# A change to a kernel

A Trainium2 kernel in Tile for eight cores. Each change is traced through the code before it is run; then its result is given, and at the end why.

## The inputs

From the reference program:

~~~python
kernel_name = 'mk_flamingo_gated_d1_seqx_r8_33a254'
~~~

The reference program's inputs, by name, type and shape, before any split over the cores:

~~~text
x: bfloat16 [16, 128, 256]
ctx_2048: bfloat16 [16, 128, 256]
g_xattn: bfloat16 [1]
g_ffn: bfloat16 [1]
L0_xattn_ssm_kernel: bfloat16 [16, 256]
L0_xattn_D: bfloat16 [16]
L0_ffn_Wg: bfloat16 [256, 8]
L0_ffn_W1: bfloat16 [8, 256, 352]
L0_ffn_W3: bfloat16 [8, 256, 352]
L0_ffn_W2: bfloat16 [8, 352, 256]
L0_ffn_sw1: bfloat16 [256, 352]
L0_ffn_sw3: bfloat16 [256, 352]
L0_ffn_sw2: bfloat16 [352, 256]
~~~

## The kernel

This version passes the check below.

~~~python
import numpy as np
import ml_dtypes
from concourse import mybir, bass
G = [list(range(8))]
BF = mybir.dt.bfloat16
HF = mybir.dt.float16
F32 = mybir.dt.float32
F32R = mybir.dt.float32r
U16 = mybir.dt.uint16
U32 = mybir.dt.uint32
ALU = mybir.AluOpType
ACT = mybir.ActivationFunctionType
AX = mybir.AxisListType
ET = mybir.EngineType
EPS = 1e-5
EIGHT = ("core_a", "core_b", "hbm")
def input_shard_spec():
    return {
        "x": (None, EIGHT, None),
        "ctx_2048": (None, EIGHT, None),
        "L0_xattn_ssm_kernel": (EIGHT, None),
        "L0_xattn_D": (EIGHT,),
        "L0_ffn_W1": (EIGHT, None, None),
        "L0_ffn_W3": (EIGHT, None, None),
        "L0_ffn_W2": (EIGHT, None, None),
    }
def kernel(tc, ins, outs):
    nc = tc.nc
    out = outs[0]
    X, C = ins["x"], ins["ctx_2048"]
    V, A, P, T, S = nc.vector, nc.scalar, nc.gpsimd, nc.tensor, nc.sync
    p = np.arange(128)
    b_, j_ = p // 8, p % 8
    before = (b_[:, None] < b_[None, :]).astype(np.float32)
    same = (b_[:, None] == b_[None, :]).astype(np.float32)
    within = same * (j_[:, None] < j_[None, :])
    bfc = np.concatenate([before, same, within - same], 1)
    iok = np.broadcast_to(np.repeat(np.arange(1, 257), 16)[None, :], (128, 4096))
    slot_base = np.broadcast_to((256.0 * np.arange(8) + 1)[None, :, None], (128, 8, 2)).reshape(128, 16)
    reset = np.ones((128, 8, 16), np.float32)
    reset[:, :, 0] = 0
    iotap = 128.0 * np.arange(16)[None, :] + p[:, None] + 1.0
    f32c = np.concatenate([iotap, slot_base, reset.reshape(128, 128)], 1).astype(np.float32)
    c_bf = nc.inline_tensor(bfc.astype(ml_dtypes.bfloat16), name="c_bf")
    c_iok = nc.inline_tensor(iok[0:1].astype(np.float16), name="c_iok")
    c_f = nc.inline_tensor(f32c, name="c_f")
    with (
        tc.sbuf_pool(name="sb", bufs=1) as sb,
        tc.sbuf_pool(name="zp", bufs=3) as zp,
        tc.psum_pool(name="pst", bufs=2) as pst,
        tc.psum_pool(name="psa", bufs=1) as psa,
        tc.manual_schedule(engines={ET.PE, ET.DVE, ET.Activation, ET.Pool, ET.SP}),
    ):
        psy_cm = tc.psum_pool(name="psy", bufs=2)
        psy = psy_cm.__enter__()
        def tile(shape, dt, name):
            return sb.tile(shape, dt, name=name)
        kpad = tile([1, 384], BF, "kpad")
        cc_t = tile([128, 2, 256], BF, "cc_t")
        xx_t = tile([128, 2, 256], BF, "xx_t")
        D_bf = tile([128, 2], BF, "D_bf")
        g_bf = tile([128, 2], BF, "g_bf")
        toep = tile([128, 2, 256], BF, "toep")
        K = ins["L0_xattn_ssm_kernel"]
        onesf = tile([128, 128], F32, "onesf")
        warm = tile([128, 256], BF, "warm")
        V.memset(warm[:], 1.0)
        V.memset(kpad[:, 0:128], 0.0)
        k1 = K[1:2, :]
        S.dma_start(out=toep[:, 1, :], in_=bass.AP(k1.tensor, k1.offset - 127, [[1, 128], [1, 256]]))
        S.dma_start(out=xx_t[:, 1, :], in_=X[:, 8:16, :])
        S.dma_start(out=cc_t[:, 1, :], in_=C[:, 8:16, :])
        S.dma_start(out=kpad[:, 128:384], in_=K[0:1, :])
        S.dma_start(out=D_bf[:], in_=ins["L0_xattn_D"][:].unsqueeze(0).broadcast_to([128, 2]))
        S.dma_start(out=g_bf[:, 0:1], in_=ins["g_xattn"][:].unsqueeze(0).broadcast_to([128, 1]))
        S.dma_start(out=cc_t[:, 0, :], in_=C[:, 0:8, :])
        S.dma_start(out=xx_t[:, 0, :], in_=X[:, 0:8, :])
        pre = tile([1, 8], F32, "pre")
        V.memset(onesf[:], 1.0)
        A.activation(pre[:], onesf[0:1, 0:8], ACT.Exp)
        kb = kpad[:, 128:384]
        S.dma_start(out=toep[:, 0, :], in_=bass.AP(kb.tensor, kb.offset - 127, [list(kb.ap[0]), [1, 128], [1, 256]]))
        S.dma_start(out=g_bf[:, 1:2], in_=ins["g_ffn"][:].unsqueeze(0).broadcast_to([128, 1]))
        wg = tile([128, 2, 8], BF, "wg")
        S.dma_start(out=wg[:], in_=ins["L0_ffn_Wg"].rearrange("(c p) e -> p c e", p=128))
        cbf = tile([128, 384], BF, "cbf")
        S.dma_start(out=cbf[:], in_=c_bf[:, :])
        bef, sam, wms = cbf[:, 0:128], cbf[:, 128:256], cbf[:, 256:384]
        cf = tile([128, 160], F32, "cf")
        S.dma_start(out=cf[:], in_=c_f[:, :])
        iotap_t, slotb, rst = cf[:, 0:16], cf[:, 16:32].rearrange("p (e h) -> p e h", e=8), cf[:, 32:160]
        def wload(w1, w3, w2, nm):
            a = tile([128, 2, 352], BF, nm + "1")
            b = tile([128, 2, 352], BF, nm + "3")
            c = tile([128, 3, 256], BF, nm + "2")
            S.dma_start(out=a[:], in_=w1.rearrange("(c p) f -> p c f", p=128))
            S.dma_start(out=b[:], in_=w3.rearrange("(c p) f -> p c f", p=128))
            S.dma_start(out=c[:, 0:2, :], in_=w2[0:256, :].rearrange("(c p) f -> p c f", p=128))
            S.dma_start(out=c[0:96, 2, :], in_=w2[256:352, :])
            return a, b, c
        sw = wload(ins["L0_ffn_sw1"][:, :], ins["L0_ffn_sw3"][:, :], ins["L0_ffn_sw2"][:, :], "s")
        iok_t = tile([128, 256, 16], HF, "iok_t")
        S.dma_start(out=iok_t[:].rearrange("p s k -> p (s k)"), in_=c_iok[0:1, :].broadcast_to([128, 4096]))
        ew = wload(ins["L0_ffn_W1"][0], ins["L0_ffn_W3"][0], ins["L0_ffn_W2"][0], "e")
        xn = tile([128, 2, 256], BF, "xn")
        xn_all = tile([128, 8, 2, 256], BF, "xn_all")
        msk = tile([128, 2, 8], BF, "msk")
        msk_all = tile([128, 8, 2, 8], BF, "msk_all")
        oe = tile([128, 2, 256], BF, "oe")
        oe_all = tile([128, 8, 2, 256], BF, "oe_all")
        fin = [tile([128, 256], BF, f"fin{h}") for h in range(2)]
        fin_all = [tile([128, 8, 256], BF, f"fin_all{h}") for h in range(2)]
        I_bf = tile([128, 128], BF, "I_bf")
        I_f = tile([128, 128], F32, "I_f")
        J_bf = tile([128, 128], BF, "J_bf")
        up = tile([128, 128], BF, "up")
        mhalf = tile([128, 2], F32, "mhalf")
        i8 = tile([128, 8], U32, "i8")
        def select(t, pattern, base, mult, op, init, fill):
            V.memset(t[:], init)
            P.affine_select(out=t[:], in_=t[:], pattern=pattern, base=base, channel_multiplier=mult, compare_op=op, fill=fill)
        select(I_bf, [[-1, 128]], 0, 1, ALU.not_equal, 0.0, 1.0)
        select(up, [[1, 128]], -127, 1, ALU.is_ge, 1.0, 0.0)
        select(J_bf, [[1, 128]], -127, 1, ALU.not_equal, 0.0, 1.0)
        select(I_f, [[-1, 128]], 0, 1, ALU.not_equal, 0.0, 1.0)
        P.memset(mhalf[:], -0.5)
        P.iota(i8[:], pattern=[[1, 8]], base=0, channel_multiplier=0)
        pid = V.partition_id()
        dump = [None]
        def heat(n, cols=256):
            for _ in range(n):
                T.matmul(dump[0][:, 0:cols], warm[:, 0:128], warm[:, 0:cols], start=True, stop=True)
        def new_dump(pool, tag):
            dump[0] = pool.tile([128, 256], F32, name="dump", tag=tag)
        new_dump(psa, "acc0")
        H = (1, 0)
        cx = [tile([128, 2, 16, 12], BF, f"cx{h}") for h in range(2)]
        ch = [tile([128, 2, 16, 8], BF, f"ch{h}") for h in range(2)]
        cl = [tile([128, 2, 16, 8], BF, f"cl{h}") for h in range(2)]
        qx = [tile([128, 2, 16, 16], F32, f"qx{h}") for h in range(2)]
        def c_transposes(h):
            pt = pst.tile([128, 2, 128], BF, name="pt", tag="pt")
            for lc in range(2):
                T.transpose(pt[:, lc, :], cc_t[:, h, lc * 128:lc * 128 + 128], I_bf[:])
            s = pt[:].rearrange("p c (b j) -> p (c b) j", j=8)
            d = cx[h][:].rearrange("p c b k -> p (c b) k")
            A.copy(d[:, :, 4:12], s)
            A.copy(d[:, :, 0:4], s[:, :, 4:8])
        def c_split(h):
            c = cx[h][:].rearrange("p c b k -> p (c b) k")[:, :, 4:12]
            f = lambda t: t[:].rearrange("p c b j -> p (c b) j")
            V.tensor_scalar(out=f(ch[h]).bitcast(U16), in0=c.bitcast(U16), scalar1=0xFFF0, scalar2=None, op0=ALU.bitwise_and)
            V.tensor_tensor(out=f(cl[h]), in0=c, in1=f(ch[h]), op=ALU.subtract)
        kvt = [[[tile([128, 784], F32R, f"kv{h}{lc}{u}") for u in range(2)] for lc in range(2)] for h in range(2)]
        def kv(eng, h, lc, u):
            c = cx[h][:, lc]
            o = kvt[h][lc][u]
            c4 = c[:, :, 4:12]
            s = (ch if u == 0 else cl)[h][:, lc]
            def win(off, step, n):
                return bass.AP(c4.tensor, c4.offset + off, [list(c4.ap[0]), [step, n], [12, 16], [1, 8]])
            eng.tensor_tensor(out=o[:, 0:256].rearrange("p (s b i) -> p s b i", s=2, b=16), in0=win(0, -4, 2),
                              in1=s.unsqueeze(1).broadcast_to([128, 2, 16, 8]), op=ALU.mult)
            eng.tensor_tensor(out=o[:, 256:784].rearrange("p (d b i) -> p d b i", d=3, b=16)[:, :, :, 0:8], in0=win(-1, -1, 3),
                              in1=s.unsqueeze(1).broadcast_to([128, 3, 16, 8]), op=ALU.mult)
        def dup(h, lc, u):
            o = kvt[h][lc][u][:, 256:784].rearrange("p (g i) -> p g i", i=11)
            A.copy(o[:, :, 8:11], o[:, :, 0:3])
        tt = tile([128, 2, 256], F32R, "tt")
        tl = tile([128, 2, 128], F32R, "tl")
        tm = tile([128, 2, 128], BF, "tm")
        DI = tile([128, 2, 128], BF, "DI")
        tg = tile([128, 2], F32, "tg")
        qs = tile([128, 2, 6], F32, "qs")
        qmv = tile([128, 2, 2], F32, "qmv")
        qve = tile([128, 2], F32, "qve")
        qrs = tile([128, 2], F32, "qrs")
        qn = tile([128, 2, 256], F32, "qn")
        def toep_mask(h):
            V.tensor_tensor(out=tm[:, h, :], in0=toep[:, h, 0:128], in1=up[:], op=ALU.mult)
        def toep_mm(h, tp, part):
            if part == 0:
                T.matmul(tp[:, 128:256], J_bf[:], toep[:, h, 128:256], start=True, stop=True)
                T.matmul(tp[:, 0:128], J_bf[:], tm[:, h, :], start=True, stop=False)
            else:
                T.matmul(tp[:, 0:128], I_bf[:], DI[:, h, :], start=False, stop=True)
                A.copy(tt[:, h, :], tp[:])
        def toep_lo(h, tp):
            V.tensor_tensor(out=tl[:, h, :], in0=tp[:, 0:128], in1=tt[:, h, 0:128].bitcast(F32), op=ALU.subtract)
        def qstats(h):
            V.bn_aggr(qmv[:, h, :], qs[:, h, :])
            V.tensor_scalar(out=qve[:, h:h + 1], in0=qmv[:, h, 1:2], scalar1=EPS, scalar2=None, op0=ALU.add)
            P.tensor_tensor(out=qrs[:, h:h + 1], in0=qve[:, h:h + 1], in1=mhalf[:, 0:1], op=ALU.pow)
        def qnorm(h):
            V.tensor_scalar(out=qrs[:, h:h + 1], in0=qrs[:, h:h + 1], scalar1=tg[:, 0:1], scalar2=None, op0=ALU.mult)
            V.tensor_scalar(out=qn[:, h, :], in0=xx_t[:, h, :], scalar1=qmv[:, h, 0:1], scalar2=qrs[:, h:h + 1], op0=ALU.subtract, op1=ALU.mult)
        def q_transposes(h):
            pt = pst.tile([128, 2, 128], F32, name="ptq", tag="pt")
            for lc in range(2):
                T.transpose(pt[:, lc, :], qn[:, h, lc * 128:lc * 128 + 128], I_f[:])
            d = qx[h][:].rearrange("p c b k -> p (c b) k")
            s = pt[:].rearrange("p c (b j) -> p (c b) j", j=8)
            A.copy(d[:, :, 4:12], s)
            d0, s4 = d[:, :, 0:4], s[:, :, 4:8]
            A.copy(bass.AP(d0.tensor, d0.offset, [list(d0.ap[0]), [16, 32], [12, 2], [1, 4]]),
                   bass.AP(s4.tensor, s4.offset, [list(s4.ap[0]), [8, 32], [-4, 2], [1, 4]]))
        def conv_passes(h, lc):
            m, s, l = tt[:, h, 0:128], tt[:, h, 128:256], tl[:, h, :]
            if lc == 0:
                return [(m, kvt[h][0][0]), (l, kvt[h][0][0]), (m, kvt[h][0][1])]
            return [(s, kvt[h][0][0]), (s, kvt[h][0][1]), (m, kvt[h][1][0]), (l, kvt[h][1][0]), (m, kvt[h][1][1])]
        def conv_tile():
            return psy.tile([128, 4, 256], F32, name="y", tag="y")
        def conv_pass(y, w, k, first, last):
            T.matmul(y[:].rearrange("p s k -> p (s k)")[:, 0:432], w, k[:, 0:432], start=first, stop=last)
            T.matmul(y[:, 2:4, 0:176], w, k[:, 432:784].rearrange("p (d i) -> p d i", d=2), start=first, stop=last)
        def conv(h, lc):
            y = conv_tile()
            ps = conv_passes(h, lc)
            for n, (w, k) in enumerate(ps):
                conv_pass(y, w, k, n == 0, n == len(ps) - 1)
            return y
        def z_mults(h, lc, y):
            z = zp.tile([128, 8, 128], F32, name="z", tag="z")
            q = qx[h][:, lc]
            q0 = q[:, :, 4:12]
            def qv(off, step, n):
                return bass.AP(q0.tensor, q0.offset + off, [list(q0.ap[0]), [step, n], [16, 16], [1, 8]])
            zz = lambda a, b: z[:, a:b].rearrange("p s (b j) -> p s b j", j=8)
            V.tensor_tensor(out=zz(0, 2), in0=y[:, 0, :].rearrange("p (s b j) -> p s b j", s=2, b=16), in1=qv(0, -4, 2), op=ALU.mult)
            y1 = y[:, 1, 0:176]
            def yv(off, step):
                return bass.AP(y1.tensor, y1.offset + off, [list(y1.ap[0]), [step, 3], [11, 16], [1, 8]])
            V.tensor_tensor(out=zz(2, 5), in0=yv(0, 256), in1=qv(-1, -1, 3), op=ALU.mult)
            V.tensor_tensor(out=zz(5, 8), in0=yv(1, 257), in1=qv(1, 1, 3), op=ALU.mult)
            return z
        def z_sum(h, lc, z):
            px = psa.tile([128, 128], F32, name=f"px{h}{lc}", tag=f"acc{lc}")
            o = px[:]
            T.matmul(o, I_bf[:], xx_t[:, h, lc * 128:lc * 128 + 128], start=True, stop=False)
            for i in range(8):
                T.matmul(o, z[:, i, :], I_f[:], is_transpose=True, start=False, stop=(i == 7))
            return px
        x1 = tile([128, 2, 256], F32, "x1")
        x1T = tile([128, 2, 2, 128], F32, "x1T")
        xs = tile([128, 2, 2, 6], F32, "xs")
        gate = tile([128, 2], F32, "gate")
        wgc = tile([128, 2, 8], F32, "wgc")
        wgf = tile([128, 2, 8], F32, "wgf")
        def half_done(h, lc, px):
            sl = slice(lc * 128, lc * 128 + 128)
            A.copy(x1[:, h, sl], px[:])
            V.bn_stats(xs[:, h, lc, :], x1[:, h, sl])
        def half_logits(h, lc):
            sl = slice(lc * 128, lc * 128 + 128)
            pt = pst.tile([128, 128], F32, name="ptx", tag="pt")
            T.transpose(pt[:], x1[:, h, sl], I_f[:])
            A.copy(x1T[:, h, lc, :], pt[:])
        def norm(h):
            mv = tile([128, 2], F32, f"nmv{h}")
            rs = tile([128, 1], F32, f"nrs{h}")
            V.bn_aggr(mv[:], xs[:, h])
            V.tensor_scalar(out=mv[:, 1:2], in0=mv[:, 1:2], scalar1=EPS, scalar2=None, op0=ALU.add)
            P.tensor_tensor(out=rs[:], in0=mv[:, 1:2], in1=mhalf[:, 0:1], op=ALU.pow)
            return mv, rs
        def act_norm(o, src, mean, rs, nm):
            nmr = tile([128, 1], F32, nm)
            V.tensor_scalar(out=nmr[:], in0=mean, scalar1=rs, scalar2=-1.0, op0=ALU.mult, op1=ALU.mult)
            A.activation(o, src, ACT.Identity, bias=nmr[:], scale=rs)
        def norm2(h, mv, rs):
            V.tensor_scalar(out=xn[:, h, :], in0=x1[:, h, :], scalar1=mv[:, 0:1], scalar2=rs[:], op0=ALU.subtract, op1=ALU.mult)
        def logit_mm(h, lc, pl):
            T.matmul(pl[:], x1T[:, h, lc, :], wgc[:, lc, :], start=(lc == 0), stop=(lc == 1))
        def route(h, pl):
            lmax = tile([128, 8], F32, f"lmax{h}")
            idx = tile([128, 8], U32, f"idx{h}")
            V.max(lmax[:], pl[:])
            V.max_index(idx[:], lmax[:], pl[:])
            V.tensor_tensor(out=msk[:, h, :], in0=i8[:], in1=idx[:, 0:1].broadcast_to([128, 8]), op=ALU.is_equal)
            return lmax
        def gates(h, pl, lmax, rs):
            nm = tile([128, 1], F32, f"nm{h}")
            ex = tile([128, 8], F32, f"ex{h}")
            se = tile([128, 1], F32, f"se{h}")
            V.tensor_scalar(out=nm[:], in0=lmax[:, 0:1], scalar1=rs[:], scalar2=-1.0, op0=ALU.mult, op1=ALU.mult)
            A.activation(ex[:], pl[:], ACT.Exp, bias=nm[:], scale=rs[:], accum_out=se[:])
            return se
        def gates2(h, se):
            V.reciprocal(gate[:, h:h + 1], se[:])
            V.tensor_scalar(out=gate[:, h:h + 1], in0=gate[:, h:h + 1], scalar1=tg[:, 1:2], scalar2=None, op0=ALU.mult)
        with tc.collective(replica_groups=G, shared_outs=[xn_all[:], msk_all[:], oe_all[:], fin_all[0][:], fin_all[1][:]], sems=8) as cc:
            def send_xn(h, sem):
                cc.remote_dma_broadcast_einops(xn_all[:, :, h, :], xn[:, h, :], remote_sem=cc.sems[sem], repeat="R p f -> S p R f")
            def send_mask(h, sem):
                cc.remote_dma_broadcast_einops(msk_all[:, :, h, :], msk[:, h, :], remote_sem=cc.sems[sem], repeat="R p f -> S p R f")
            tp1 = pst.tile([128, 256], F32, name="tp", tag="pt")
            heat(9)
            toep_mask(1)
            V.bn_stats(qs[:, 1, :], xx_t[:, 1, :])
            qstats(1)
            toep_mm(1, tp1, 0)
            heat(4)
            c_transposes(1)
            c_split(1)
            P.tensor_tensor(out=DI[:], in0=I_bf[:].unsqueeze(1).broadcast_to([128, 2, 128]), in1=D_bf[:].unsqueeze(2).broadcast_to([128, 2, 128]), op=ALU.mult)
            A.activation(tg[:, 0:1], g_bf[:, 0:1], ACT.Tanh)
            kv(P, 1, 0, 1)
            heat(5)
            toep_mm(1, tp1, 1)
            kv(V, 1, 0, 0)
            qnorm(1)
            dup(1, 0, 0)
            heat(3)
            y10 = conv_tile()
            (p0, p1, p2) = conv_passes(1, 0)
            c_transposes(0)
            conv_pass(y10, *p0, True, False)
            q_transposes(1)
            toep_lo(1, tp1)
            dup(1, 0, 1)
            kv(V, 1, 1, 0)
            kv(P, 1, 1, 1)
            conv_pass(y10, *p1, False, False)
            conv_pass(y10, *p2, False, True)
            dup(1, 1, 0)
            c_split(0)
            toep_mask(0)
            tp0 = pst.tile([128, 256], F32, name="tp", tag="pt")
            toep_mm(0, tp0, 0)
            toep_mm(0, tp0, 1)
            dup(1, 1, 1)
            z10 = z_mults(1, 0, y10)
            y11 = conv(1, 1)
            kv(P, 0, 0, 1)
            V.bn_stats(qs[:, 0, :], xx_t[:, 0, :])
            toep_lo(0, tp0)
            qstats(0)
            kv(V, 0, 0, 0)
            dup(0, 0, 1)
            px = z_sum(1, 0, z10)
            A.copy(x1[:, 1, 0:128], px[:])
            dup(0, 0, 0)
            kv(P, 0, 1, 0)
            kv(P, 0, 1, 1)
            y00 = conv(0, 0)
            V.tensor_scalar(out=qrs[:, 0:1], in0=qrs[:, 0:1], scalar1=tg[:, 0:1], scalar2=None, op0=ALU.mult)
            act_norm(qn[:, 0, :], xx_t[:, 0, :], qmv[:, 0, 0:1], qrs[:, 0:1], "qnm")
            z11 = z_mults(1, 1, y11)
            half_logits(1, 0)
            q_transposes(0)
            V.bn_stats(xs[:, 1, 0, :], x1[:, 1, 0:128])
            px = z_sum(1, 1, z11)
            dup(0, 1, 0)
            half_done(1, 1, px)
            dup(0, 1, 1)
            y01 = conv(0, 1)
            z00 = z_mults(0, 0, y00)
            mv1, rs1 = norm(1)
            A.copy(wgf[:], wg[:])
            pw = pst.tile([128, 8], F32, name="pw", tag="pt")
            half_logits(1, 1)
            for lc in range(2):
                T.matmul(pw[:], onesf[:], wgf[:, lc, :], start=(lc == 0), stop=(lc == 1))
            act_norm(xn[:, 1, :], x1[:, 1, :], mv1[:, 0:1], rs1[:], "xnm")
            send_xn(1, 0)
            px = z_sum(0, 0, z00)
            for lc in range(2):
                V.scalar_tensor_tensor(out=wgc[:, lc, :], in0=pw[:], scalar=-1.0 / 256, in1=wgf[:, lc, :], op0=ALU.mult, op1=ALU.add)
            z01 = z_mults(0, 1, y01)
            pl1 = pst.tile([128, 8], F32, name="pl", tag="pt")
            logit_mm(1, 0, pl1)
            logit_mm(1, 1, pl1)
            half_done(0, 0, px)
            lm1 = route(1, pl1)
            send_mask(1, 1)
            se1 = gates(1, pl1, lm1, rs1)
            half_logits(0, 0)
            pl0 = pst.tile([128, 8], F32, name="pl", tag="pt")
            logit_mm(0, 0, pl0)
            px = z_sum(0, 1, z01)
            new_dump(psa, "acc0")
            heat(2)
            half_done(0, 1, px)
            half_logits(0, 1)
            heat(3)
            logit_mm(0, 1, pl0)
            mv0, rs0 = norm(0)
            lm0 = route(0, pl0)
            norm2(0, mv0, rs0)
            send_mask(0, 2)
            send_xn(0, 3)
            heat(6)
            se0 = gates(0, pl0, lm0, rs0)
            A.activation(tg[:, 1:2], g_bf[:, 1:2], ACT.Tanh)
            gates2(1, se1)
            gates2(0, se0)
            cc.wait_inc(cc.sems[1], 16, acquire=[msk_all[:, :, 1, :]])
            cc.wait_inc(cc.sems[2], 16, acquire=[msk_all[:, :, 0, :]])
            cc.wait_inc(cc.sems[0], 16, acquire=[xn_all[:, :, 1, :]])
            cc.wait_inc(cc.sems[3], 16, acquire=[xn_all[:, :, 0, :]])
            def hidden_mm(w, rhs, f, n0, n, ph):
                m = 128 if f < 2 else 96
                for u in range(2):
                    for dc in range(2):
                        T.matmul(ph[0:m, u, :], w[u][:, dc, f * 128:f * 128 + m], rhs[:, dc, n0:n0 + n], start=(dc == 0), stop=(dc == 1))
            def hidden_act(f, n, ph):
                m = 128 if f < 2 else 96
                sl = zp.tile([128, 256], F32, name="sl", tag="sl")
                A.activation(sl[0:m, 0:n], ph[0:m, 0, :], ACT.Silu)
                return sl
            def hidden_mul(hT, f, n0, n, ph, sl):
                m = 128 if f < 2 else 96
                V.tensor_tensor(out=hT[0:m, f, n0:n0 + n], in0=ph[0:m, 1, :], in1=sl[0:m, 0:n], op=ALU.mult)
            def ffn_out(w, hT, po, t):
                for f in range(3):
                    m = 128 if f < 2 else 96
                    T.matmul(po[:], hT[0:m, f, t * 128:t * 128 + 128], w[2][0:m, f, :], start=(f == 0), stop=(f == 2))
            psy_cm.__exit__(None, None, None)
            psf_cm = tc.psum_pool(name="psf", bufs=4)
            psf = psf_cm.__enter__()
            xnT = tile([128, 2, 256], BF, "xnT")
            for h in H:
                pt = pst.tile([128, 2, 128], BF, name="ptn", tag="pt")
                for dc in range(2):
                    T.transpose(pt[:, dc, :], xn[:, h, dc * 128:dc * 128 + 128], I_bf[:])
                A.copy(xnT[:, :, h * 128:h * 128 + 128], pt[:])
            shT = tile([128, 3, 256], BF, "shT")
            phs = [psf.tile([128, 2, 256], F32, name=f"ph{f}", tag="y") for f in range(3)]
            sls = []
            for f in range(1):
                hidden_mm(sw, xnT, f, 0, 256, phs[f])
                sls.append(hidden_act(f, 256, phs[f]))
            mo = tile([128, 16], BF, "mo")
            sc16 = tile([128, 16], BF, "sc16")
            posm = tile([128, 16], HF, "posm")
            Pk = tile([128, 256, 16], BF, "Pk")
            mt = tile([128, 8, 16], BF, "mt")
            scan = tile([128, 8, 16], BF, "scan")
            V.tensor_copy(mo[:], msk_all[:].rearrange("p c h e -> p (c h) e")[:, :, bass.ds(pid, 1)].rearrange("p k o -> p (k o)"))
            V.tensor_tensor_scan(out=sc16[:], data0=onesf[:, 0:16], data1=mo[:], initial=0.0, op0=ALU.mult, op1=ALU.add)
            pm16 = pst.tile([128, 16], F32, name="pm16", tag="pt")
            T.matmul(pm16[:], wms, mo[:], start=True, stop=False)
            T.matmul(pm16[:], bef, sc16[:, 15:16].broadcast_to([128, 16]), start=False, stop=False)
            T.matmul(pm16[:], sam, sc16[:], start=False, stop=True)
            for f in range(1, 3):
                hidden_mm(sw, xnT, f, 0, 256, phs[f])
                sls.append(hidden_act(f, 256, phs[f]))
            heat(4)
            V.tensor_copy(mt[:], msk_all[:].rearrange("p c h e -> p e (c h)"))
            V.scalar_tensor_tensor(out=posm[:], in0=pm16[:], scalar=1.0, in1=mo[:], op0=ALU.add, op1=ALU.mult)
            def onehots(s):
                V.tensor_tensor(out=Pk[:, s * 128:s * 128 + 128, :], in0=posm[:].unsqueeze(1).broadcast_to([128, 128, 16]),
                                in1=iok_t[:, s * 128:s * 128 + 128, :], op=ALU.is_equal)
            onehots(0)
            V.tensor_tensor_scan(out=scan[:].rearrange("p e k -> p (e k)"), data0=rst, data1=mt[:].rearrange("p e k -> p (e k)"),
                                 initial=0.0, op0=ALU.mult, op1=ALU.add)
            for f in range(3):
                hidden_mul(shT, f, 0, 256, phs[f], sls[f])
            onehots(1)
            base = tile([128, 2, 256], F32, "base")
            pp = pst.tile([128, 8, 16], F32, name="pp", tag="pt")
            xdT = tile([128, 2, 256], BF, "xdT")
            ehT = tile([128, 3, 256], BF, "ehT")
            order = [2 * c + 1 for c in range(8)] + [2 * c for c in range(8)]
            def dispatch(s, pd, ks):
                for n in ks:
                    k = order[n]
                    for dc in range(2):
                        T.matmul(pd[dc], xn_all[:, k // 2, k % 2, dc * 128:dc * 128 + 128], Pk[:, s * 128:s * 128 + 128, k], start=(n == 0), stop=(n == 15))
            def evac(s, pd):
                for dc in range(2):
                    A.copy(xdT[:, dc, s * 128:s * 128 + 128], pd[dc])
            pd = [[(psf if s == 0 else psa).tile([128, 128], F32, name=f"pd{s}{dc}", tag="y" if s == 0 else f"acc{dc}") for dc in range(2)] for s in range(2)]
            pd = [[t[:] for t in u] for u in pd]
            dispatch(0, pd[0], range(16))
            evac(0, pd[0])
            T.matmul(pp[:], wms, mt[:], start=True, stop=False)
            T.matmul(pp[:], bef, scan[:, :, 15:16].broadcast_to([128, 8, 16]), start=False, stop=False)
            T.matmul(pp[:], sam, scan[:], start=False, stop=True)
            own_m = mt[:].rearrange("p e (c h) -> p e c h", h=2)[:, :, bass.ds(pid, 1), :]
            own_p = pp[:].rearrange("p e (c h) -> p e c h", h=2)[:, :, bass.ds(pid, 1), :]
            own = tile([128, 8, 2], F32, "own")
            keep = tile([128, 8, 2], F32, "keep")
            V.tensor_tensor(out=own[:], in0=own_p, in1=slotb, op=ALU.add)
            V.scalar_tensor_tensor(out=keep[:], in0=own_p, scalar=256.0, in1=own_m, op0=ALU.is_lt, op1=ALU.mult)
            V.tensor_tensor(out=own[:], in0=own[:], in1=keep[:], op=ALU.mult)
            sid = tile([128, 2], F32, "sid")
            V.tensor_reduce(out=sid[:], in_=own[:].rearrange("p e h -> p h e"), axis=AX.X, op=ALU.add)
            dg = tile([128, 2, 128], F32, "dg")
            for h in range(2):
                V.tensor_scalar(out=dg[:, h, :], in0=I_f[:], scalar1=sid[:, h:h + 1], scalar2=None, op0=ALU.mult)
            dispatch(1, pd[1], range(6))
            ps_ = pst.tile([128, 256], F32, name="ps_", tag="pt")
            sl_bc = tile([128, 256], HF, "sl_bc")
            Q = tile([128, 16, 256], BF, "Q")
            half = [[2 * e + s for e in range(8)] for s in range(2)]
            def make_q(ks):
                for k in ks:
                    V.tensor_scalar(out=Q[:, k, :], in0=sl_bc[:], scalar1=iotap_t[:, k:k + 1], scalar2=None, op0=ALU.is_equal)
            def expert_hidden(s):
                phs = [psf.tile([128, 2, 128], F32, name=f"pe{f}", tag="y") for f in range(3)]
                sl = []
                for f in range(3):
                    hidden_mm(ew, xdT, f, s * 128, 128, phs[f])
                    sl.append(hidden_act(f, 128, phs[f]))
                for f in range(3):
                    hidden_mul(ehT, f, s * 128, 128, phs[f], sl[f])
            expert_hidden(0)
            T.matmul(ps_[:], onesf[:], dg[:].rearrange("p h t -> p (h t)"), start=True, stop=True)
            A.copy(sl_bc[:], ps_[:])
            make_q(half[0][0:2])
            dispatch(1, pd[1], range(6, 11))
            pe0 = pst.tile([128, 256], F32, name="pe0", tag="pt")
            ffn_out(ew, ehT, pe0, 0)
            dispatch(1, pd[1], range(11, 16))
            A.copy(oe[:, 0, :], pe0[:])
            cc.remote_dma_broadcast_einops(oe_all[:, :, 0, :], oe[:, 0, :], remote_sem=cc.sems[4], repeat="R p f -> S p R f")
            evac(1, pd[1])
            make_q(half[0][2:4])
            expert_hidden(1)
            pe1 = pst.tile([128, 256], F32, name="pe1", tag="pt")
            ffn_out(ew, ehT, pe1, 1)
            A.copy(oe[:, 1, :], pe1[:])
            cc.remote_dma_broadcast_einops(oe_all[:, :, 1, :], oe[:, 1, :], remote_sem=cc.sems[5], repeat="R p f -> S p R f")
            cc.wait_inc(cc.sems[4], 16, acquire=[oe_all[:, :, 0, :]])
            cc.wait_inc(cc.sems[5], 16, acquire=[oe_all[:, :, 1, :]])
            pos_ = [psf.tile([128, 256], F32, name=f"po{h}", tag="y") for h in range(2)]
            for h in range(2):
                ffn_out(sw, shT, pos_[h], h)
            for h in range(2):
                V.scalar_tensor_tensor(out=base[:, h, :], in0=pos_[h][:], scalar=tg[:, 1:2], in1=x1[:, h, :], op0=ALU.mult, op1=ALU.add)
            make_q(half[0][4:8] + half[1])
            pm = [psa.tile([128, 256], F32, name=f"pm{h}", tag=f"acc{h}") for h in range(2)]
            def combine(h, s):
                for n, k in enumerate(half[s]):
                    T.matmul(pm[h][:], Q[:, k, h * 128:h * 128 + 128], oe_all[:, k // 2, s, :], start=(s == 0 and n == 0), stop=(s == 1 and n == 7))
            combine(0, 0)
            combine(1, 0)
            for h in range(2):
                combine(h, 1)
                V.scalar_tensor_tensor(out=fin[h][:], in0=pm[h][:], scalar=gate[:, h:h + 1], in1=base[:, h, :], op0=ALU.mult, op1=ALU.add)
                cc.remote_dma_broadcast_einops(
                    fin_all[h][:], fin[h][:].rearrange_multi_partition("(b j) l -> b j l", j=8),
                    remote_sem=cc.sems[6 + h], repeat="R b j l -> S (b R) j l")
            for h in range(2):
                cc.wait_inc(cc.sems[6 + h], 16, acquire=[fin_all[h][:]])
            psf_cm.__exit__(None, None, None)
        for h in range(2):
            (S if h == 0 else A).dma_start(out=out.rearrange("b (c h j) l -> h (b c) (j l)", h=2, j=8)[h], in_=fin_all[h][:].rearrange("p j l -> p (j l)"))
~~~

## The check

Each version is built for the chip and then run in the instruction-level simulator with its race detector on. The run must end, and the outputs must be finite and agree with the reference within bounds. A version can fail by a data race, a semaphore race, a deadlock, NaN or inf, wrong values, a read of memory that it has not written, or a refusal by the build. The simulator fills memory that was never written with NaN and refuses most reads of bytes that still belong to an earlier tile. Tile gives a tile its slot at its first write; tiles of one tag take their slots in the order in which the code first writes them, while other ready work may be reordered; a deadlock over slots is found when the kernel is built.

## Change 1, to the kernel above

~~~diff
--- before.py
+++ after.py
@@ -220,7 +220,7 @@
             for n, (w, k) in enumerate(ps):
                 conv_pass(y, w, k, n == 0, n == len(ps) - 1)
             return y
-        def z_mults(h, lc, y):
+        def z_mults(h, lc, y, *between):
             z = zp.tile([128, 8, 128], F32, name="z", tag="z")
             q = qx[h][:, lc]
             q0 = q[:, :, 4:12]
@@ -228,10 +228,14 @@
                 return bass.AP(q0.tensor, q0.offset + off, [list(q0.ap[0]), [step, n], [16, 16], [1, 8]])
             zz = lambda a, b: z[:, a:b].rearrange("p s (b j) -> p s b j", j=8)
             V.tensor_tensor(out=zz(0, 2), in0=y[:, 0, :].rearrange("p (s b j) -> p s b j", s=2, b=16), in1=qv(0, -4, 2), op=ALU.mult)
+            if between:
+                between[0]()
             y1 = y[:, 1, 0:176]
             def yv(off, step):
                 return bass.AP(y1.tensor, y1.offset + off, [list(y1.ap[0]), [step, 3], [11, 16], [1, 8]])
             V.tensor_tensor(out=zz(2, 5), in0=yv(0, 256), in1=qv(-1, -1, 3), op=ALU.mult)
+            for f in between[1:]:
+                f()
             V.tensor_tensor(out=zz(5, 8), in0=yv(1, 257), in1=qv(1, 1, 3), op=ALU.mult)
             return z
         def z_sum(h, lc, z):
@@ -315,9 +319,9 @@
             (p0, p1, p2) = conv_passes(1, 0)
             c_transposes(0)
             conv_pass(y10, *p0, True, False)
+            dup(1, 0, 1)
             q_transposes(1)
             toep_lo(1, tp1)
-            dup(1, 0, 1)
             kv(V, 1, 1, 0)
             kv(P, 1, 1, 1)
             conv_pass(y10, *p1, False, False)
@@ -328,59 +332,71 @@
             tp0 = pst.tile([128, 256], F32, name="tp", tag="pt")
             toep_mm(0, tp0, 0)
             toep_mm(0, tp0, 1)
+            kv(V, 0, 0, 0)
             dup(1, 1, 1)
-            z10 = z_mults(1, 0, y10)
+            kv(P, 0, 0, 1)
+            z10 = z_mults(1, 0, y10, lambda: V.bn_stats(qs[:, 0, :], xx_t[:, 0, :]),
+                          lambda: V.bn_aggr(qmv[:, 0, :], qs[:, 0, :]))
+            V.tensor_scalar(out=qve[:, 0:1], in0=qmv[:, 0, 1:2], scalar1=EPS, scalar2=None, op0=ALU.add)
+            P.tensor_tensor(out=qrs[:, 0:1], in0=qve[:, 0:1], in1=mhalf[:, 0:1], op=ALU.pow)
             y11 = conv(1, 1)
-            kv(P, 0, 0, 1)
-            V.bn_stats(qs[:, 0, :], xx_t[:, 0, :])
             toep_lo(0, tp0)
-            qstats(0)
-            kv(V, 0, 0, 0)
+            dup(0, 0, 0)
+            kv(P, 0, 1, 0)
+            kv(P, 0, 1, 1)
             dup(0, 0, 1)
             px = z_sum(1, 0, z10)
             A.copy(x1[:, 1, 0:128], px[:])
-            dup(0, 0, 0)
-            kv(P, 0, 1, 0)
-            kv(P, 0, 1, 1)
             y00 = conv(0, 0)
-            V.tensor_scalar(out=qrs[:, 0:1], in0=qrs[:, 0:1], scalar1=tg[:, 0:1], scalar2=None, op0=ALU.mult)
-            act_norm(qn[:, 0, :], xx_t[:, 0, :], qmv[:, 0, 0:1], qrs[:, 0:1], "qnm")
-            z11 = z_mults(1, 1, y11)
-            half_logits(1, 0)
+            z11 = z_mults(1, 1, y11, lambda: None,
+                          lambda: V.tensor_scalar(out=qrs[:, 0:1], in0=qrs[:, 0:1], scalar1=tg[:, 0:1], scalar2=None, op0=ALU.mult),
+                          lambda: V.bn_stats(xs[:, 1, 0, :], x1[:, 1, 0:128]))
+            V.tensor_scalar(out=qn[:, 0, :], in0=xx_t[:, 0, :], scalar1=qmv[:, 0, 0:1], scalar2=qrs[:, 0:1], op0=ALU.subtract, op1=ALU.mult)
+            px = z_sum(1, 1, z11)
             q_transposes(0)
-            V.bn_stats(xs[:, 1, 0, :], x1[:, 1, 0:128])
-            px = z_sum(1, 1, z11)
             dup(0, 1, 0)
-            half_done(1, 1, px)
+            A.copy(x1[:, 1, 128:256], px[:])
             dup(0, 1, 1)
             y01 = conv(0, 1)
-            z00 = z_mults(0, 0, y00)
-            mv1, rs1 = norm(1)
+            mv1 = tile([128, 2], F32, "nmv1")
+            rs1 = tile([128, 1], F32, "nrs1")
+            nmr1 = tile([128, 1], F32, "nmr1")
+            def x_stats():
+                V.bn_stats(xs[:, 1, 1, :], x1[:, 1, 128:256])
+            def x_aggr():
+                V.bn_aggr(mv1[:], xs[:, 1])
+            z00 = z_mults(0, 0, y00, lambda: None, x_stats)
+            x_aggr()
             A.copy(wgf[:], wg[:])
+            half_logits(1, 0)
             pw = pst.tile([128, 8], F32, name="pw", tag="pt")
-            half_logits(1, 1)
             for lc in range(2):
                 T.matmul(pw[:], onesf[:], wgf[:, lc, :], start=(lc == 0), stop=(lc == 1))
-            act_norm(xn[:, 1, :], x1[:, 1, :], mv1[:, 0:1], rs1[:], "xnm")
+            px00 = z_sum(0, 0, z00)
+            half_logits(1, 1)
+            def centre():
+                for lc in range(2):
+                    V.scalar_tensor_tensor(out=wgc[:, lc, :], in0=pw[:], scalar=-1.0 / 256, in1=wgf[:, lc, :], op0=ALU.mult, op1=ALU.add)
+            V.tensor_scalar(out=mv1[:, 1:2], in0=mv1[:, 1:2], scalar1=EPS, scalar2=None, op0=ALU.add)
+            P.tensor_tensor(out=rs1[:], in0=mv1[:, 1:2], in1=mhalf[:, 0:1], op=ALU.pow)
+            z01 = z_mults(0, 1, y01, centre, lambda: V.tensor_scalar(out=nmr1[:], in0=mv1[:, 0:1], scalar1=rs1[:], scalar2=-1.0, op0=ALU.mult, op1=ALU.mult))
+            A.copy(x1[:, 0, 0:128], px00[:])
+            A.activation(xn[:, 1, :], x1[:, 1, :], ACT.Identity, bias=nmr1[:], scale=rs1[:])
             send_xn(1, 0)
-            px = z_sum(0, 0, z00)
-            for lc in range(2):
-                V.scalar_tensor_tensor(out=wgc[:, lc, :], in0=pw[:], scalar=-1.0 / 256, in1=wgf[:, lc, :], op0=ALU.mult, op1=ALU.add)
-            z01 = z_mults(0, 1, y01)
+            V.bn_stats(xs[:, 0, 0, :], x1[:, 0, 0:128])
             pl1 = pst.tile([128, 8], F32, name="pl", tag="pt")
             logit_mm(1, 0, pl1)
             logit_mm(1, 1, pl1)
-            half_done(0, 0, px)
-            lm1 = route(1, pl1)
+            px = z_sum(0, 1, z01)
+            lg1 = tile([128, 8], F32, "lg1")
+            V.tensor_copy(lg1[:], pl1[:])
+            lm1 = route(1, lg1)
             send_mask(1, 1)
-            se1 = gates(1, pl1, lm1, rs1)
+            new_dump(psa, "acc0")
             half_logits(0, 0)
+            half_done(0, 1, px)
             pl0 = pst.tile([128, 8], F32, name="pl", tag="pt")
             logit_mm(0, 0, pl0)
-            px = z_sum(0, 1, z01)
-            new_dump(psa, "acc0")
-            heat(2)
-            half_done(0, 1, px)
             half_logits(0, 1)
             heat(3)
             logit_mm(0, 1, pl0)
@@ -390,6 +406,7 @@
             send_mask(0, 2)
             send_xn(0, 3)
             heat(6)
+            se1 = gates(1, lg1, lm1, rs1)
             se0 = gates(0, pl0, lm0, rs0)
             A.activation(tg[:, 1:2], g_bf[:, 1:2], ACT.Tanh)
             gates2(1, se1)
~~~

### Trace

1. The hunks, in the diff's order.
 - `z_mults` takes `*between`: one callable after the first multiply, the rest after the second. It touches `z`, `y`, `qx` on V.
 - `dup(1, 0, 1)` moves ahead of `q_transposes(1)` on the A queue (`kvt[1][0][1]`).
 - `kv(V, 0, 0, 0)` and `kv(P, 0, 0, 1)` move ahead of `z10`. The `qs/qmv/qve/qrs` chain for h=0 is written out around it, and the `dup(0,0,*)` and `kv(P,0,1,*)` calls are reordered.
 - `qn[:, 0, :]` is made on V instead of A. `z_sum(1, 1, z11)` precedes `q_transposes(0)`, and the `x1` copies are split from their `bn_stats`.
 - `norm(1)` becomes explicit tiles `nmv1`, `nrs1`, `nmr1`. `half_logits(1, 0)` moves after `conv(0, 1)` (tag `pt`), and `px00` gets its own name (`acc0`).
 - `centre` and the `nmr1` product run inside `z01`. `lg1` copies `pl1`, `new_dump` moves up, and `heat(2)` goes.
 - `se1 = gates(1, lg1, lm1, rs1)` moves after `send_xn(0, 3)`.

2. `manual_schedule` names all five engines, so each queue is taken in code order. Can the callables run in the wrong place or be skipped? For `z10`, `between[0]` is `bn_stats` and `between[1:]` holds one `bn_aggr`: statistics precede aggregation. For `z11`, slot 0 is `lambda: None`, then the `qrs` multiply, then `bn_stats(xs[:, 1, 0, :])`. For `z00`, it is nothing, then `x_stats`. For `z01`, it is `centre`, then `nmr1`. Every callable runs once, at trace time, inside its own `z_mults`.

3. Are the early products ready? `kv(V, 0, 0, 0)` reads `cx[0]` and `ch[0]`; `kv(P, 0, 0, 1)` reads `cx[0]` and `cl[0]`. The writers are `c_transposes(0)` on A and `c_split(0)` on V, both earlier in the text. `dup(1, 0, 1)` reads what `kv(P, 1, 0, 1)` wrote before `heat(5)`. It needs nothing from `q_transposes(1)`, so the swap on A adds no cycle.

4. Does the Pool queue stall in a ring? Its order is `kv(P,1,1,1)`, `kv(P,0,0,1)`, pow of `qrs[:, 0:1]`, `kv(P,0,1,0)`, `kv(P,0,1,1)`, pow of `rs1`. The first pow waits for V's `qve`, behind `z10`. `z10` needs `y10`, whose passes use `kvt[1][0]` only, and `qx[1]`. None of these comes from a later Pool instruction, so the pow is reached.

5. The A queue then holds `dup(0,0,0)`, `dup(0,0,1)` and the copy of `x1[:, 1, 0:128]`. `dup(0,0,0)` follows its V writer, and `dup(0,0,1)` its Pool writer. The `bn_stats` inside `z11` makes V wait for that copy, hence for `z_sum(1, 0, z10)` on T, which stands before `conv(0, 0)` and needs only `z10`. Is there a V-to-T ring? The last multiply of `z11` is needed by `z_sum(1, 1)`, later on T. No ring.

6. Slots of `y`, two buffers: `y10` and `y11`, then `y00` takes over from `y10` after `z10`, and `y01` from `y11` after `z11`. On T the order is `conv(0,0)`, `z_sum(1,1)`, `q_transposes(0)`, `conv(0,1)`; `z11` is issued on V before anything that needs `y01`. For `z`, three buffers: `z01` needs `z10` released by `z_sum(1, 0)`, long past.

7. `qn[:, 0, :]` now comes from V: `in0=xx_t`, `scalar1` the mean, `scalar2` `qrs`, subtract then multiply, all in SBUF. That equals the former `rs*x - mean*rs`. `qrs` has been multiplied by `tg[:, 0:1]` inside `z11`, before this line. Its read on the same engine is a true dependency; the Trainium skill's Vector engine page warns that the pipeline drain alone does not make that safe, but Tile generates the semaphore from the tracked read-after-write.

8. Tag `pt`, two buffers, in first-write order: `tp0`, `ptq`(0), `ptx`(1,0), `pw`, `ptx`(1,1), `pl1`, `ptx`(0,0), `pl0`, `ptx`(0,1).
 - `ptq`(0) and `ptx`(1,0): predecessors `ptq`(1) and `tp0` are read out by the A copies and by `toep_lo(0, tp0)`, all earlier.
 - `pw` follows `ptq`(0), freed by its A copies; `ptx`(1,1) follows `ptx`(1,0), freed by its A copy.
 - `pl1` needs `pw` freed by `centre`, inside `z01` after its first multiply. That multiply needs `y01` and `qx[0]`, both earlier on T and A. T reaches `pl1` after `half_logits(1, 1)` and waits for V only there.
 - `ptx`(0,0) follows `ptx`(1,1), copied out by A.
 - `pl0` needs `pl1` free. Would the late `gates(1, ...)` hold it? No: it reads `lg1`, and `route(1, lg1)` does too. The only reader of `pl1` is `V.tensor_copy(lg1[:], pl1[:])`, ahead of anything on V that depends on `pl0`.

9. Tag `acc0`, one buffer: the first dump, `px10`, `px00`, the second dump. `px00` follows the copy of `x1[:, 1, 0:128]`. The second dump is created before `half_logits(0, 0)` but first written at `heat(3)`, after `px00` was copied by A. `acc1`: `px11` is copied on A before `px` is rebound; `px01` follows. The name `px` at `half_done(0, 1, px)` is `z_sum(0, 1, z01)`, and `px00` keeps its own name, so no half is swapped.

10. V inside `z01` waits at `nmr1` for Pool's `rs1`, which waits for `mv1[:, 1:2]` plus EPS, issued before `z01`. A waits for `nmr1` at the `xn[:, 1, :]` activation. Before it stand the copies of `ptx`(1,0), `ptx`(1,1) and `px00`, none of them dependent on `z01`. After `z01`, V waits at `bn_stats(xs[:, 0, 0, :])` for the `px00` copy, which stands ahead of that activation. The chain goes one way.

11. Values for h=1: `x_aggr` reads `xs[:, 1]`, with [1,0] written in `z11` and [1,1] in `z00`. `wgc` is complete from `centre` before `logit_mm(1, 0, pl1)`, and both `x1T[:, 1, lc, :]` are copied by then. For h=0, `xs[:, 0, 0, :]` is written explicitly and `xs[:, 0, 1, :]` by `half_done`, before `norm(0)`. `lg1` is an fp32 copy of fp32, so the maximum, index and exponent are unchanged.

12. Sends keep their sequence `send_xn(1,0)`, `send_mask(1,1)`, `send_mask(0,2)`, `send_xn(0,3)`, one semaphore each, and the waits for 16 are untouched. The new tiles are a few dozen bytes per partition, under names used nowhere else now that `norm(1)` is not called.

13. Is a partial sum in `pl0` cleared between its two matmuls? The `ptx`(0,1) transpose and the `heat(3)` matmuls go to other tiles. PSUM pads to a bank, and the PSUM page confines a first matmul's clearing to its own bank.

14. Weighing: no ring, stale name or unwritten read was found. The riskiest new access is `pl0` reusing the bank of `pl1` while gating for h=1 is still to come; `V.tensor_copy(lg1[:], pl1[:])` closes it. The forecast is a pass.

Verdict before the run: it passes the check (chance of passing: 88 in 100).

### Result

The version passed the check.

## Why change 1 passed

A near version deadlocked:

~~~text
concourse.bass_interp.DeadlockException: Deadlock detected!
Tile ptx_459 (needed by I-460, InstMatmult from kernel.py::261) is waiting for a slot of tag 'pt' of pool 'pst' (bufs=2); all of that tag's slots are held by pl_432, pl_457.
If the tiles on a line above must be live at the same time, raise bufs= for their tag or give some of them another tag.
Core 0, ins I-461, InstTensorCopy from kernel.py::262 deadlocked waiting for instruction I-460, InstMatmult from kernel.py::261 to complete in instruction I-461
Core 0, ins I-462, InstMatmult from kernel.py::132 deadlocked waiting for instruction I-460, InstMatmult from kernel.py::261 to start in instruction I-462
[cut]
~~~

From that version to this one:

~~~diff
--- before.py
+++ after.py
@@ -389,5 +389,7 @@
             logit_mm(1, 1, pl1)
             px = z_sum(0, 1, z01)
-            lm1 = route(1, pl1)
+            lg1 = tile([128, 8], F32, "lg1")
+            V.tensor_copy(lg1[:], pl1[:])
+            lm1 = route(1, lg1)
             send_mask(1, 1)
             new_dump(psa, "acc0")
@@ -405,5 +407,5 @@
             send_xn(0, 3)
             heat(6)
-            se1 = gates(1, pl1, lm1, rs1)
+            se1 = gates(1, lg1, lm1, rs1)
             se0 = gates(0, pl0, lm0, rs0)
             A.activation(tg[:, 1:2], g_bf[:, 1:2], ACT.Tanh)
~~~

The weak place is tag `pt` of pool `pst`, with two slots. `half_logits(0, 1)` needs one while `pl0` is open: its closing `logit_mm(0, 1, pl0)` reads the `x1T` that this half-logit copies out. So `pl1` must be released before then. `V.tensor_copy(lg1[:], pl1[:])` does that: `route(1, lg1)` and `gates(1, lg1, lm1, rs1)` read SBUF, leaving the copy as the last reader of `pl1`.

The near version passed `pl1` to `gates`, whose `A.activation(ex[:], pl[:], ACT.Exp, ...)` is traced after `half_logits(0, 1)`. The message says `ptx_459` waits while `pl_432` and `pl_457` hold both slots; `pl1` and `pl0` are the only tiles the code names `pl`. I-461 is likely `A.copy(x1T[:, h, lc, :], pt[:])`, waiting for transpose I-460; I-462 is likely the first `heat(3)` matmul behind it on T. The Exp that frees `pl1` stands behind that copy on A, and the closing matmul that the last readers of `pl0` wait for stands behind that transpose on T, so neither slot can open. The rule comes from the code's order under `manual_schedule` and the message; the build-time deadlock yields no program.

The kernel before the change called `gates(1, pl1, lm1, rs1)` ahead of `half_logits(0, 0)`, which protected it there.

On a chip. No chip run of this version is shown, and a pass in the simulator leaves that open.

The trace in hindsight. The forecast was right. Step 8 decided it by finding the single early reader of `pl1`, but it named the wrong tile as the one at risk.

Step 8 is false in "`pl0` needs `pl1` free": the near message shows `pl_432` and `pl_457` held together, so `pl0` got a slot with `pl1` still live, likely the one `ptx`(0,0) had left. The tile that needs `pl1` gone is `ptx`(0,1), which the step lists but never tests. Step 14 repeats this in "`pl0` reusing the bank of `pl1`": the deciding reuse is by `ptx`(0,1).

Step 8's "`pl1` needs `pw` freed" rests on the same guess of strict rotation; `ptx`(1,1), whose copy on A waits for nothing in `z01`, could give the slot too. Its "waits for V only there" holds for `centre` alone: `z_sum(0, 0, z00)`, earlier on T, already waits for V. The pass settles the ring doubts of steps 4, 5 and 10 for the simulator.

To carry over. When a PSUM tile's last reader is moved later in a manually scheduled kernel, count the live tiles of its tag at every first write up to that reader, including a transpose made while another accumulation of the tag is still open. Check too whether the releasing read sits behind that transpose's consumer on the same queue.
